# A change to a kernel

A Trainium2 kernel in Tile. Each change is traced through the code before it is run; then its result is given, and at the end why.

## The inputs

From the reference program:

~~~python
kernel_name = 'mk_seq_preln_d1_jaxref_r8_09df77'
_drawn_inputs = setup_inputs
def setup_inputs(seed: int=0):
    np.random.seed(seed)
    _w = jnp.asarray
    def _L0_attn_setup():
        import jax, jax.numpy as jnp
        import numpy as np
        HIDDEN = 512
        HEADS = 32
        D_K = HIDDEN // HEADS
        key = jax.random.key(seed)
        ks = jax.random.split(key, 5)
        scale = 1.0 / np.sqrt(HIDDEN)
        x = jax.random.normal(ks[0], (2, 256, HIDDEN), dtype=jnp.float32)
        w_q = jax.random.uniform(ks[1], (HIDDEN, HIDDEN), jnp.float32, -scale, scale)
        w_k = jax.random.uniform(ks[2], (HIDDEN, HIDDEN), jnp.float32, -scale, scale)
        w_v = jax.random.uniform(ks[3], (HIDDEN, HIDDEN), jnp.float32, -scale, scale)
        w_o = jax.random.uniform(ks[4], (HIDDEN, HIDDEN), jnp.float32, -scale, scale)
        return {'x': x, 'w_q': w_q, 'w_k': w_k, 'w_v': w_v, 'w_o': w_o}
    _L0_attn_in = _L0_attn_setup()
    def _L0_ffn_setup():
        import jax, jax.numpy as jnp
        import numpy as np
        import math
        SQRT7 = math.sqrt(7.0)
        EPS = 1e-05
        def int4_quant(x):
            beta = jnp.mean(jnp.abs(x), axis=-1, keepdims=True)
            x_q = jnp.clip(jnp.round(x * SQRT7 / (beta + EPS)), -8, 7)
            return x_q * (beta * SQRT7) / SQRT7
        def int8_quant(x):
            gamma = jnp.max(jnp.abs(x), axis=-1, keepdims=True)
            x_q = jnp.clip(jnp.round(x * 127.0 / (gamma + EPS)), -128, 127)
            return x_q * gamma / 127.0
        def bitlinear(x, w, scale):
            w_mean = jnp.mean(jnp.abs(w))
            w_q = jnp.clip(jnp.round(w / (w_mean + EPS)), -1.0, 1.0)
            w_eff = w_q * w_mean * scale
            return jnp.einsum('...i,oi->...o', x, w_eff)
        key = jax.random.key(seed)
        ks = jax.random.split(key, 4)
        H, I = (512, 1376)
        B, S = (2, 256)
        x = jax.random.normal(ks[0], (B, S, H), dtype=jnp.float32)
        w_gate = jax.random.uniform(ks[1], (I, H), jnp.float32, -1.0, 1.0) / np.sqrt(H)
        w_up = jax.random.uniform(ks[2], (I, H), jnp.float32, -1.0, 1.0) / np.sqrt(H)
        w_down = jax.random.uniform(ks[3], (H, I), jnp.float32, -1.0, 1.0) / np.sqrt(I)
        ones = jnp.ones((1,), jnp.float32)
        return {'x': x, 'w_gate': w_gate, 'w_up': w_up, 'w_down': w_down, 's_gate': ones, 's_up': ones, 's_down': ones}
    _L0_ffn_in = _L0_ffn_setup()
    _d = {'L0_attn_x': _L0_attn_in['x'], 'L0_attn_w_q': _L0_attn_in['w_q'], 'L0_attn_w_k': _L0_attn_in['w_k'], 'L0_attn_w_v': _L0_attn_in['w_v'], 'L0_attn_w_o': _L0_attn_in['w_o'], 'L0_ffn_w_gate': _L0_ffn_in['w_gate'], 'L0_ffn_w_up': _L0_ffn_in['w_up'], 'L0_ffn_w_down': _L0_ffn_in['w_down'], 'L0_ffn_s_gate': _L0_ffn_in['s_gate'], 'L0_ffn_s_up': _L0_ffn_in['s_up'], 'L0_ffn_s_down': _L0_ffn_in['s_down']}
    _x0 = _d['L0_attn_x']
    _d['L0_attn_x'] = jax.random.normal(jax.random.fold_in(jax.random.key(seed), 1), (2, 1024, 512), dtype=_x0.dtype)
    del _x0
    return _d
def setup_inputs(seed=0):
    import zlib
    import numpy as np
    out = dict(_drawn_inputs(seed))
    spreads = {}
    factors = {}
    for name, (base, spread) in spreads.items():
        noise = np.random.default_rng([zlib.crc32(name.encode()), seed]).standard_normal(out[name].shape)
        drawn = base * np.exp(spread * noise) if base else spread * noise
        out[name] = jnp.asarray(drawn.astype(out[name].dtype))
    for name, factor in factors.items():
        out[name] = (out[name] * factor).astype(out[name].dtype)
    return out
~~~

## The kernel

This version passes the check below. Parts that the changes do not touch are left out, as marked.

~~~python
import math
from collections import deque
from contextlib import ExitStack
import concourse.bass as bass
import concourse.tile as tile
from concourse import mybir
from concourse._compat import with_exitstack
from concourse.masks import make_identity
F32 = mybir.dt.float32
F32R = mybir.dt.float32r
BF16 = mybir.dt.bfloat16
FP8 = mybir.dt.float8e4
I32 = mybir.dt.int32
AF = mybir.ActivationFunctionType
ALU = mybir.AluOpType
AX = mybir.AxisListType
PSUM = bass.MemoryType.PSUM
DRAM = bass.MemoryType.DRAM
P = 128
SQRT7 = math.sqrt(7.0)
EPS = 1e-5
MAGIC = 1.5 * 2.0**23
RSQRT_SEED = 0x5F3759DF
SWAP16 = list(range(16, 32)) + list(range(16))
class Fillers:
    URGENT = 16
    WIDTH = {"proj": 4, "norm": 2, "ffn": 10, "back": 99}
    def __init__(self):
        self.now = self.slot = 0
        self.tasks = {kind: [] for kind in self.WIDTH}
        self.done = set()
        self.scores = 0
        self.held = []
        self.kind = "o"
    def add(self, name, gen, after=(), kind="proj", due=1e9):
        self.tasks[kind].append(
            {
                "name": name, "gen": gen, "after": set(after), "wake": 0, "take": False, "kind": "",
                "short": False, "due": due, "list": kind, "begun": False,
            }
        )
        self.tasks[kind].sort(key=lambda t: t["due"])
    def _bank(self):
        self.held = [x for x in self.held if x[1] is None or x[1] > self.now]
        kinds = [k for k, _ in self.held]
        if "o" not in kinds:
            return "o"
        return "s" if kinds.count("s") < self.scores else ""
    def _ready(self, task):
        if task["wake"] > self.now or not task["after"] <= self.done:
            return False
        return not task["take"] or self._bank()
    def _step(self, task):
        task["begun"] = True
        if task["take"]:
            task["take"] = False
            task["kind"] = self.kind = self._bank()
            self.held.append((task["kind"], None))
        try:
            what = next(task["gen"])
        except StopIteration:
            self.tasks[task["list"]].remove(task)
            self.done.add(task["name"])
            return 0.0
        if what[0] == "pe":
            return what[1]
        if what[0] == "gap":
            task["wake"] = self.now + what[1]
        elif what[0] == "take":
            task["take"] = True
            task["short"] = len(what) > 1
        else:
            task["short"] = False
            self.held.remove((task["kind"], None))
            self.held.append((task["kind"], self.now + 1))
        return 0.0
    def _candidates(self):
        proj, norm, ffn = (self.tasks[k][: self.WIDTH[k]] for k in ("proj", "norm", "ffn"))
        urgent = [t for t in proj if t["due"] - self.slot < self.URGENT]
        return urgent + norm + ffn + proj[len(urgent) :]
    def urgent(self):
        return any(t["due"] - self.slot < self.URGENT for t in self.tasks["proj"])
    def left(self):
        return any(self.tasks.values())
    def _back(self):
        for task in list(self.tasks["back"]):
            if self._ready(task):
                self._step(task)
        for kind in ("proj", "norm"):
            for task in self.tasks[kind][: self.WIDTH[kind]]:
                if not task["begun"] and self._ready(task):
                    self._step(task)
    def run(self, budget, short=False):
        self._back()
        while budget > 0:
            task = next((t for t in self._candidates() if self._ready(t) and t["short"] >= short), None)
            if task is None:
                break
            budget -= self._step(task)
        self.now += 1
        return budget
    def turn(self):
        self._back()
        for task in self._candidates():
            while task in self.tasks[task["list"]] and self._ready(task):
                if self._step(task):
                    break
        self.now += 1
    def ensure(self, *names):
        start = self.now
        while not set(names) <= self.done:
            self.run(1e9)
            assert self.now - start < 400, names
@with_exitstack
def kernel_body(
    ctx: ExitStack,
    tc: tile.TileContext,
    x: bass.AP,
    wqT: bass.AP,
    wkT: bass.AP,
    wvT: bass.AP,
    woT: bass.AP,
    wgT: bass.AP,
# ... lines 124 to 129 left out
):
    nc = tc.nc
    ctx.enter_context(tc.manual_schedule())
    B, S, H = x.shape
    I = wgT.shape[1]
    NT = S // P
    KC = H // P
    NG = H // P
    QB = 512
    NQ = S // QB
    TQ = QB // P
    FC = (I + P - 1) // P
    SCALE = 0.25
    LEAD = 2
    const = ctx.enter_context(tc.tile_pool(name="const", bufs=1))
    sb = ctx.enter_context(tc.tile_pool(name="sb", bufs=1))
    sp = ctx.enter_context(tc.tile_pool(name="sp", bufs=3))
    dram = ctx.enter_context(tc.tile_pool(name="dram", bufs=1, space=DRAM))
    ps_s = ctx.enter_context(tc.tile_pool(name="ps_s", bufs=3, space=PSUM))
    ps_a = ctx.enter_context(tc.tile_pool(name="ps_a", bufs=1, space=PSUM))
    ps_o = ctx.enter_context(tc.tile_pool(name="ps_o", bufs=1, space=PSUM))
    fill = Fillers()
    eye = sb.tile([P, 512], F32, tag="tmp", name="eye", bufs=3)[:, :P]
    make_identity(nc, eye)
    identb = const.tile([P, P], BF16, name="identb")
    nc.vector.tensor_copy(identb, eye)
    identr = const.tile([P, P], F32R, name="identr")
    nc.vector.tensor_copy(identr, eye)
    ident = identr.bitcast(F32)
    onesr = const.tile([P, P], F32R, name="onesr")
# ... lines 160 to 162 left out
    lowrow = const.tile([P, 1], F32, name="lowrow")
# ... lines 164 to 166 left out
    second = const.tile([P, 1], I32, name="second")
# ... lines 168 to 170 left out
    negmagic = const.tile([P, 1], F32, name="negmagic")
    nc.vector.memset(negmagic, -MAGIC)
    mcols = [const.tile([P, TQ, P], F32R, name=f"mcols{k}") for k in range(2)]
    vst = [const.tile([P, 2, 4, 4, 32], F32, name=f"vst{k}") for k in range(1)]
# ... lines 175 to 180 left out
    wscale = [const.tile([P, 1], F32, name=f"wscale{m}") for m in range(3)]
    wg = const.tile([P, KC, I], FP8, name="wg")
    wu = const.tile([P, KC, I], FP8, name="wu")
    wd = const.tile([P, FC, H], FP8, name="wd")
    def wide(name):
        return sb.tile([P, 512], F32, tag="wide", name=name, bufs=2)
    def scores_psum(name):
        return ps_s.tile([P, 2, QB], F32, tag="s", name=name)
    def spare(name, dtype=F32, cols=512):
        if fill.kind == "s":
            return ps_s.tile([P, 2 * cols], dtype, tag="s", name=name)[:, :cols]
        return ps_o.tile([P, cols], dtype, tag="o", name=name)
    def inverse_root(dst, var, k, name):
        a = sp.tile([P, k], F32, tag="ra", name=f"ra_{name}")
        t = sp.tile([P, k], F32, tag="rt", name=f"rt_{name}")
        y = sp.tile([P, k], F32, tag="ry", name=f"ry_{name}")
        nc.vector.tensor_scalar(a, var, EPS, None, ALU.add)
        nc.vector.tensor_scalar(
            t.bitcast(I32), a.bitcast(I32), 1, None, ALU.logical_shift_right
        )
        nc.vector.tensor_scalar(
            y.bitcast(I32), t.bitcast(I32), -1, RSQRT_SEED, ALU.mult, ALU.add
        )
        for i in range(3):
            nc.vector.tensor_tensor(t, y, y, ALU.mult)
            nc.vector.scalar_tensor_tensor(t, t, -0.5, a, ALU.mult, ALU.mult)
            nc.vector.scalar_tensor_tensor(dst if i == 2 else y, t, 1.5, y, ALU.add, ALU.mult)
    xnT = {}
    def norm_inputs(b, half, fast, need=()):
        tiles = range(4 * half, 4 * half + 4)
        xs = {}
        for t in tiles:
            xs[t] = sb.tile([P, H], F32, tag="x", name=f"x_{b}_{t}", bufs=4)
            nc.sync.dma_start(xs[t], x[b, t * P : (t + 1) * P, :])
        yield ("gap", 4)
        mv = sp.tile([P, 4, 2], F32, tag="mv1", name=f"mv1_{b}_{half}")
        for i, t in enumerate(tiles):
            st = sp.tile([P, 6], F32, tag="bn", name=f"bn1_{b}_{t}")
            nc.vector.bn_stats(st, xs[t])
            nc.vector.bn_aggr(mv[:, i, :], st)
            yield ("gap", 1)
        r = sp.tile([P, 4], F32, tag="rstd1", name=f"rstd1_{b}_{half}")
        inverse_root(r, mv[:, :, 1], 4, f"1_{b}_{half}")
        yield ("gap", 0)
        yield from done(need)
        xnT[b, half] = sb.tile([P, KC, QB], F32, tag=f"xnT{half}", name=f"xnT{b}_{half}")
        for i, t in enumerate(tiles):
            nc.vector.tensor_scalar(
                xs[t], xs[t], mv[:, i, 0:1], r[:, i : i + 1], ALU.subtract, ALU.mult
            )
            if not fast:
                yield ("gap", 1)
            yield ("take",)
            ps = spare(f"psx_{b}_{t}")
            for c in range(KC):
                nc.tensor.transpose(ps[:, c * P : (c + 1) * P], xs[t][:, c * P : (c + 1) * P], ident)
            nc.scalar.copy(
                xnT[b, half][:, :, i * P : (i + 1) * P], ps.rearrange("p (c t) -> p c t", c=KC)
            )
            yield ("give",)
            yield ("pe", 700.0)
    qD = {
        (b, g, h): dram.tile([2, 8 * 32, QB], F32, name=f"qD_{b}_{g}_{h}")
        for b in range(B)
        for g in range(NG)
        for h in range(NQ)
    }
    kD = {(b, g): dram.tile([8 * 32, S], F32, name=f"kD_{b}_{g}") for b in range(B) for g in range(NG)}
    vD = {
        (b, g, s): dram.tile([P, NT, P], F32, name=f"vD_{b}_{g}_{s}")
        for b in range(B)
        for g in range(NG)
        for s in range(2)
    }
    wt = {}
    def done(names):
        while not set(names) <= fill.done:
            yield ("gap", 1)
    def proj_weights(ap, g, name):
        w = sb.tile([P, KC, P], F32, tag="w", name=name, bufs=4)
        nc.sync.dma_start(
            w, ap.rearrange("(c p) e -> p c e", p=P)[:, :, g * P : (g + 1) * P]
        )
        return w
    def project_qk(b, g, which, h, have):
        if which == 1 and h == 1:
            w = wt.pop((b, g))
        else:
            w = proj_weights((wqT, wkT)[which], g, f"w{'qk'[which]}_{b}_{g}_{h}")
            if which == 1:
                wt[b, g] = w
            yield ("gap", 4)
        yield from done(have)
        yield ("take",)
        name = f"{'qk'[which]}_{b}_{g}_{h}"
        ps = spare(f"ps{name}")
        for c in range(KC):
            nc.tensor.matmul(
                ps, w[:, c, :], xnT[b, h][:, c, :], start=(c == 0), stop=(c == KC - 1)
            )
            if c < KC - 1:
                yield ("pe", 860.0)
        hi = sb.tile([P, QB], F32R, tag="hi", name=f"hi_{name}", bufs=2)
        lo = sb.tile([P, QB], F32R, tag="lo", name=f"lo_{name}", bufs=2)
        full = sb.tile([P, QB], F32, tag="full", name=f"full_{name}", bufs=1)
        nc.scalar.copy(full, ps)
        nc.gpsimd.tensor_copy(hi, full)
        nc.gpsimd.tensor_tensor(lo, full, hi.bitcast(F32), ALU.subtract)
        yield ("give",)
        yield ("pe", 860.0)
        yield ("gap", 3)
        for l, part in enumerate((hi, lo)):
            if which == 0:
                dst = qD[b, g, h][l].rearrange("(e a d) q -> a e d q", a=2, d=16)
                for a in range(2):
                    nc.sync.dma_start(dst[a], part.bitcast(F32))
            else:
                dst = kD[b, g].rearrange("(e l d) q -> l e d q", l=2, d=16)[l]
                nc.sync.dma_start(dst[:, :, h * QB : (h + 1) * QB], part.bitcast(F32))
            yield ("gap", 1)
    def doubled(w, s, name):
        d = sb.tile([P, 2, QB], F32, tag="e", name=name, bufs=4)[:, 0, :]
        d = d.rearrange("p (c r a d) -> p c r a d", c=KC, r=4, a=2)
        src = w.rearrange("p c (r s d) -> p c r s d", s=2, d=16)[:, :, :, s, :]
        for a in range(2):
            nc.gpsimd.tensor_copy(d[:, :, :, a, :], src)
        return d.rearrange("p c r a d -> p c (r a d)")
    def first_qk(n, which, h, w):
        b, hq, g, s = steps[n]
        name = f"{'qk'[which]}1_{n}_{h}"
        ps = spare(f"ps{name}")
        for c in range(KC):
            nc.tensor.matmul(
                ps, w[:, c, :], xnT[b, h][:, c, :], start=(c == 0), stop=(c == KC - 1)
            )
        if which == 0:
            qst[n] = [sb.tile([P, QB], F32R, tag="qst", name=f"qst_{n}_{l}", bufs=6) for l in range(2)]
            nc.scalar.copy(qst[n][0], ps)
            nc.vector.tensor_tensor(qst[n][1], ps, qst[n][0].bitcast(F32), ALU.subtract)
            return
        if h == 0:
            kst[n] = sb.tile([P, S], F32R, tag="kst", name=f"kst_{n}", bufs=3)
        hi = sb.tile([P, QB], F32R, tag="hi", name=f"hi_{name}", bufs=2)
        nc.scalar.copy(hi, ps)
        nc.vector.scalar_tensor_tensor(
            kst[n][:, h * QB : (h + 1) * QB], hi.bitcast(F32), lowrow, ps, ALU.mult, ALU.add
        )
    def step_k(n):
        b, _, g, s = steps[n]
        return kD[b, g].rearrange("(r s e) q -> s r e q", r=4, s=2)[s]
    def project_v(b, g, half, have):
        w = proj_weights(wvT, g, f"wv_{b}_{g}_{half}")
        yield ("gap", 4)
        yield from done(have)
        yield ("take",)
        ps = spare(f"psv_{b}_{g}_{half}")
        for i in range(4):
            for c in range(KC):
                nc.tensor.matmul(
                    ps[:, i * P : (i + 1) * P],
                    xnT[b, half][:, c, i * P : (i + 1) * P],
                    w[:, c, :],
                    start=(c == 0),
                    stop=(c == KC - 1),
                )
            if i < 3:
                yield ("pe", 940.0)
        v = vst[0]
        src = ps.rearrange("p (t r s d) -> p t r s d", t=4, r=4, s=2)
        for s in range(2):
            nc.scalar.copy(v[:, s, :, :, 16 * s : 16 * s + 16], src[:, :, :, s, :])
        for s in range(2):
            nc.gpsimd.dma_start(
                vD[b, g, s][:, 4 * half : 4 * half + 4, :],
                v[:, s].rearrange("p t r e -> p t (r e)"),
            )
        yield ("give",)
        yield ("pe", 940.0)
# ... lines 359 to 363 left out
    def load_k(n):
        kst[n] = sb.tile([P, S], F32R, tag="kst", name=f"kst_{n}", bufs=3)
        nc.sync.dma_start(kst[n].bitcast(F32), step_k(n))
    def load_q(n):
        b, h, g, s = steps[n]
        qst[n] = []
        for l in range(2):
            q = sb.tile([P, QB], F32R, tag="qst", name=f"qst_{n}_{l}", bufs=6)
            rows = qD[b, g, h][l].rearrange("(r s e) q -> s r e q", r=4, s=2)[s]
            nc.sync.dma_start(q.bitcast(F32), rows)
            qst[n].append(q)
    def load_v(n):
        b, h, g, s = steps[n]
        vt[n] = sb.tile([P, NT, 4, 32], F32, tag="v", name=f"v_{n}", bufs=2)
        nc.sync.dma_start(vt[n].rearrange("p t r e -> p (t r e)"), vD[b, g, s].rearrange("p t e -> p (t e)"))
    def max_tile(n, i, j):
        if i == 0 and n not in pm:
            pm[n] = sp.tile([P, TQ, 2, 4], F32, tag="pm", name=f"pm_{n}")
        return scores_psum(f"psm_{n}_{i}_{j}")
    def max_mm(n, i, j, ps, l):
        kh, t = divmod(i, TQ)
        for r in (2 * j, 2 * j + 1):
            rows = slice(32 * r, 32 * r + 32)
            nc.tensor.matmul(
                ps[:, r % 2, :],
                qst[n][l][rows, t * P : (t + 1) * P],
                kst[n][rows, kh * QB : (kh + 1) * QB],
                start=(l == 0),
                stop=(l == 1),
            )
    def max_reduce(n, i, j, ps):
        kh, t = divmod(i, TQ)
        nc.vector.tensor_reduce(pm[n][:, t, kh, 2 * j : 2 * j + 2], ps, AX.X, ALU.max, negate=True)
    def max_parts(n):
        m = sp.tile([P, TQ, 4], F32, tag="m", name=f"m_{n}")
        p = pm.pop(n)
        nc.vector.tensor_tensor(m, p[:, :, 0, :], p[:, :, 1, :], ALU.min)
        cols = mcols[n % 2].rearrange("p t (r c) -> p t r c", r=4)
        nc.vector.tensor_copy(cols[:, :, :, 0], m)
        nc.vector.tensor_tensor(cols[:, :, :, 1], m, cols[:, :, :, 0].bitcast(F32), ALU.subtract)
    def max_rows(n):
        ps = scores_psum(f"psn_{n}")[:, 0, :]
        for t in range(TQ):
            nc.tensor.matmul(
                ps[:, t * P : (t + 1) * P], mcols[n % 2][:, t, :], identr, start=True, stop=True
            )
        mrow[n] = sb.tile([P, QB], F32R, tag="mrow", name=f"mrow_{n}", bufs=2)
        nc.scalar.copy(mrow[n], ps)
    probs = {}
    def exp_mm(n, i, j, ps, l):
        for r in (2 * j, 2 * j + 1):
            rows = slice(32 * r, 32 * r + 32)
            if l < 2:
                left, right = kst[n][rows, i * P : (i + 1) * P], qst[n][l][rows, :]
            else:
                rows = slice(32 * r, 32 * r + 2)
                left, right = onesr[rows, :], mrow[n][rows, :]
            nc.tensor.matmul(ps[:, r % 2, :], left, right, start=(l == 0), stop=(l == 2))
    def exponentials(n, i, j, ps):
        e = sb.tile([P, 2, QB], F32, tag="e", name=f"e_{n}_{i}_{j}", bufs=4)
        nc.scalar.activation(e, ps, AF.Exp, scale=SCALE)
        probs.setdefault((n, i), {})[j] = e
# ... lines 426 to 438 left out
    acc, po, OT = {}, {}, {}
    def weigh_values(n, i):
        if i == 0:
            acc[n] = ps_a.tile([P, QB], F32, tag="a", name=f"pso_{n}")
# ... lines 443 to 451 left out
        if i == NT - 1:
            po[n] = sb.tile([P, QB], F32, tag="po", name=f"po_{n}", bufs=3)
            nc.scalar.copy(po[n], acc[n])
    def normalise(n):
        b, h, g, _ = steps[n]
        p0, p1 = po.pop(n - 1), po.pop(n)
        dD = dram.tile([4, 2, QB], F32, name=f"dD_{n}")
        rD = dram.tile([4, 2, QB], F32, name=f"rD_{n}")
# ... lines 460 to 464 left out
        den = sp.tile([P, k], F32, tag="den", name=f"den_{n}", bufs=2)
# ... lines 466 to 469 left out
        yield ("gap", 2)
        nc.sync.dma_start(bass.AP(rD.tensor, rD.offset, [[k, P], [1, k]]), den)
        yield ("gap", 3)
        rden = sb.tile([P, QB], F32, tag="rden", name=f"rden_{n}", bufs=1)
        nc.sync.dma_start(
            rden, bass.AP(rD.tensor, rD.offset, [[QB, 8], [0, 16], [1, QB]])
        )
        yield ("gap", 4)
        OT[b, h, g] = sb.tile([P, QB], F32, tag="OT", name=f"OT_{b}_{h}_{g}", bufs=5)
        nc.gpsimd.tensor_tensor(OT[b, h, g], p0, rden, ALU.mult)
    def normalise_last(n):
        b, h, g, _ = steps[n]
        p0, p1 = po.pop(n - 1), po.pop(n)
        den = sb.tile([P, QB], F32, tag="rden", name=f"den_{n}", bufs=1)
        nc.scalar.copy(den, acc.pop(n))
        ot = sb.tile([P, QB], F32, tag="OT", name=f"OT_{b}_{h}_{g}", bufs=5)
        for i in range(TQ):
            cols = slice(i * P, (i + 1) * P)
            nc.vector.copy_predicated(den[:, cols], second.to_broadcast([P, P]), p0[:, cols])
            nc.vector.copy_predicated(p0[:, cols], second.to_broadcast([P, P]), p1[:, cols])
            nc.vector.stream_shuffle(den[:, cols], den[:, cols], SWAP16)
            nc.vector.reciprocal(den[:, cols], den[:, cols])
            nc.vector.tensor_tensor(ot[:, cols], p0[:, cols], den[:, cols], ALU.mult)
        OT[b, h, g] = ot
    wo = []
    def load_wo():
        for g in range(NG):
            t = const.tile([P, H], F32, name=f"wo{g}")
            nc.sync.dma_start(t, woT[g * P : (g + 1) * P, :])
            wo.append(t)
        yield ("gap", 1)
    mats = (
        [
            (ap, [(c, n, P, min(512, I - n)) for c in range(KC) for n in range(0, I, 512)])
            for ap in (wgT, wuT)
        ]
        + [(wdT, [(c, 0, min(P, I - c * P), H) for c in range(FC)])]
    )
    wsum, whalf = {}, {}
    def load_raw(m, i, name):
        ap, parts = mats[m]
        c, n, rows, cols = parts[i]
        t = sb.tile([P, 512], F32, tag="raw", name=f"{name}{m}_{c}_{n}", bufs=4)
        nc.gpsimd.dma_start(t[:rows, :cols], ap[c * P : c * P + rows, n : n + cols])
        return t
    def weight_sums():
        for m in range(3):
            wsum[m] = const.tile([P, 12], F32, name=f"wsum{m}")
# ... lines 518 to 520 left out
        for k in range(len(todo) + 3):
            if k < len(todo):
                raw.append(load_raw(*todo[k], "raw"))
            if k >= 3:
                m, i = todo[k - 3]
                c, n, rows, cols = mats[m][1][i]
                junk = sb.tile([P, 512], BF16, tag="junk", name=f"junk{m}_{i}", bufs=1)
# ... lines 528 to 534 left out
    def weight_means():
        tot = sp.tile([P, 3], F32, tag="wtot", name="wtot")
# ... lines 537 to 539 left out
        ps = spare("pswm")
        nc.tensor.matmul(ps[:, 0:3], ones, tot, start=True, stop=True)
        mean = sp.tile([P, 3], F32, tag="wmean", name="wmean")
# ... lines 543 to 547 left out
        h = const.tile([P, 3, 2], F32, name="whalf")
# ... lines 549 to 551 left out
    def weight_quant(m):
# ... lines 553 to 556 left out
        for i, (c, n, rows, cols) in enumerate(parts):
            if i + 2 < len(parts):
                raw.append(load_raw(m, i + 2, "raws"))
            w = raw.popleft()[:rows, :cols]
            low = sb.tile([P, 512], BF16, tag="low", name=f"low{m}_{i}", bufs=2)[:rows, :cols]
            nc.gpsimd.tensor_scalar(low, w, h[:rows, m, 1:2], None, ALU.is_lt)
            yield ("gap", 1)
            nc.vector.scalar_tensor_tensor(
                (wg, wu, wd)[m][:rows, c, n : n + cols], w, h[:rows, m, 0:1], low, ALU.is_gt, ALU.subtract,
                saturate=False,
            )
            yield ("gap", 1)
    x2, stat = {}, {}
    def until(*what):
        while any(order >= 0 and f"{stage}_{order}" not in fill.done for stage, order in what):
            yield ("gap", 1)
    def output_proj(b, h, tiles):
        k = f"{b}_{h}_{tiles[0]}"
        w = len(tiles)
        xr = {}
        def residual(i):
            t = h * TQ + i
            xr[i] = wide(f"xr_{b}_{t}")
            nc.sync.dma_start(xr[i], x[b, t * P : (t + 1) * P, :])
        residual(tiles[0])
        mv = sp.tile([P, TQ, 2], F32, tag="mv2", name=f"mv2_{k}", bufs=3)[:, :w, :]
        for j, i in enumerate(tiles):
            if j + 1 < w:
                residual(tiles[j + 1])
            yield ("take",)
            ps = spare(f"psy_{b}_{h}_{i}")
            for g in range(NG):
                while (b, h, g) not in OT:
                    yield ("gap", 1)
                nc.tensor.matmul(
                    ps,
                    OT[b, h, g][:, i * P : (i + 1) * P],
                    wo[g],
                    start=(g == 0),
                    stop=(g == NG - 1),
                )
                if g < NG - 1:
                    yield ("pe", 860.0)
            yield from until(("ffn", (b * NQ + h) * TQ + i - 6))
            x2[b, h, i] = sb.tile([P, H], F32, tag="x2", name=f"x2_{b}_{h}_{i}", bufs=6)
            nc.vector.tensor_tensor(x2[b, h, i], ps, xr.pop(i), ALU.add)
            yield ("give",)
            yield ("pe", 860.0)
            st = sp.tile([P, 6], F32, tag="bn", name=f"bn2_{b}_{h}_{i}")
            nc.vector.bn_stats(st, x2[b, h, i])
            nc.vector.bn_aggr(mv[:, j, :], st)
        r, neg, dev, beta, a, c3, cg = (
            sp.tile([P, TQ], F32, tag=tag, name=f"{tag}_{k}", bufs=3)[:, :w]
            for tag in ("rstd2", "neg", "dev", "beta", "a4", "c3", "cg")
        )
        inverse_root(r, mv[:, :, 1], w, f"2_{k}")
        nc.vector.tensor_scalar(neg, mv[:, :, 0], -1.0, None, ALU.mult)
        yield ("gap", 1)
        for j, i in enumerate(tiles):
            junk = sb.tile([P, 512], BF16, tag="junk", name=f"junkx_{b}_{h}_{i}", bufs=1)
            nc.scalar.activation(
                junk, x2[b, h, i], AF.Abs, bias=neg[:, j : j + 1], accum_out=dev[:, j : j + 1]
            )
        yield ("gap", 1)
        nc.vector.scalar_tensor_tensor(beta, dev, 1.0 / H, r, ALU.mult, ALU.mult)
        nc.vector.tensor_scalar(a, beta, EPS, None, ALU.add)
        nc.vector.reciprocal(a, a)
        nc.vector.scalar_tensor_tensor(a, a, SQRT7, r, ALU.mult, ALU.mult)
        nc.vector.tensor_scalar(cg, beta, wscale[0], None, ALU.mult)
        nc.vector.tensor_tensor(cg, cg, cg, ALU.mult)
        nc.vector.scalar_tensor_tensor(c3, beta, wscale[1], cg, ALU.mult, ALU.mult)
        for j, i in enumerate(tiles):
            stat[b, h, i] = (mv[:, j, 0:1], a[:, j : j + 1], c3[:, j : j + 1])
    chunks = [(n, min(512, I - n)) for n in range(0, I, 512)]
    xqT, inter, iq = {}, {}, {}
    def ffn_input(b, h, i, last):
        k = f"{b}_{h}_{i}"
        order = (b * NQ + h) * TQ + i
        yield from until(("input", order - 1), ("product", order - 2))
        mean, a, _ = stat[b, h, i]
        xt = x2[b, h, i]
        xn = sb.tile([P, H], F32, tag="tmp", name=f"xn2_{k}", bufs=3)
        if last:
            nc.vector.tensor_scalar(xn, xt, mean, a, ALU.subtract, ALU.mult)
        else:
            nc.gpsimd.tensor_scalar(xn, xt, mean, a, ALU.subtract, ALU.mult)
            yield ("gap", 2)
        nc.vector.tensor_scalar(xn, xn, -8.0, 7.0, ALU.max, ALU.min)
        xq = sb.tile([P, H], BF16, tag="xq", name=f"xq_{k}", bufs=1)
        nc.vector.tensor_scalar(xq, xn, MAGIC, -MAGIC, ALU.add, ALU.add)
        if not last:
            yield ("gap", 1)
        yield ("take", "short")
        ps = spare(f"psxq_{k}", BF16, 1024)
        for c in range(KC):
            nc.tensor.transpose(ps[:, c * P : (c + 1) * P], xq[:, c * P : (c + 1) * P], identb)
        xqT[order] = sb.tile([P, KC, P], BF16, tag="xqT", name=f"xqT_{k}", bufs=2)
        nc.scalar.copy(xqT[order].rearrange("p c t -> p (c t)"), ps[:, : KC * P])
        yield ("give",)
        yield ("pe", 300.0)
        yield ("gap", 1)
    chunks = [(n, min(512, I - n)) for n in range(0, I, 512)]
    def ffn_product(b, h, i, last):
        k = f"{b}_{h}_{i}"
# ... lines 661 to 663 left out
        inter[order] = sb.tile([P, I], F32, tag="inter", name=f"inter_{k}", bufs=2)
        g2 = {}
        def product(name, w, n, size):
            ps = spare(name)[:, :size]
            for c in range(KC):
                nc.tensor.matmul(
                    ps, xT[:, c, :], w[:, c, n : n + size], start=(c == 0), stop=(c == KC - 1)
                )
            return ps
        def gate(j):
            n, size = chunks[j]
            yield ("take",)
            ps = product(f"pg_{k}_{n}", wg, n, size)
            g2[j] = sb.tile([P, 512], F32, tag="g2", name=f"g2_{k}_{n}", bufs=2)[:, :size]
            nc.scalar.activation(g2[j], ps, AF.Relu)
            if last:
                nc.scalar.activation(g2[j], g2[j], AF.Square)
            else:
                nc.gpsimd.tensor_tensor(g2[j], g2[j], g2[j], ALU.mult)
            yield ("give",)
            yield ("pe", 900.0)
        def up(j):
            n, size = chunks[j]
            yield ("take",)
            ps = product(f"pu_{k}_{n}", wu, n, size)
            nc.vector.tensor_tensor(inter[order][:, n : n + size], ps, g2.pop(j), ALU.mult)
            yield ("give",)
            yield ("pe", 900.0)
        for f, j in ((gate, 0), (gate, 1), (up, 0), (gate, 2), (up, 1), (up, 2)):
            yield from f(j)
    def ffn_output(b, h, i, last):
        k = f"{b}_{h}_{i}"
        t = h * TQ + i
        order = (b * NQ + h) * TQ + i
        yield from until(("product", order))
        c3 = stat[b, h, i][2]
        v = inter.pop(order)
        gm, d, f, cd = (
            sp.tile([P, 1], F32, tag=s, name=f"{s}_{k}", bufs=4) for s in ("gm", "d8", "f8", "cd")
        )
        nc.vector.tensor_reduce(gm, v, AX.X, ALU.max, apply_absolute_value=True)
        yield ("gap", 1)
        nc.vector.tensor_scalar(gm, gm, c3, None, ALU.mult)
        nc.vector.tensor_scalar(d, gm, EPS, None, ALU.add)
        nc.vector.reciprocal(d, d)
        nc.vector.tensor_scalar(f, d, 127.0, c3, ALU.mult, ALU.mult)
        nc.vector.tensor_scalar(cd, gm, 1.0 / 127.0, wscale[2], ALU.mult, ALU.mult)
        yield ("gap", 1)
        nc.vector.tensor_scalar(v, v, f, MAGIC, ALU.mult, ALU.add)
        yield ("gap", 1)
        iq = sb.tile([P, I], BF16, tag="iq", name=f"iq_{k}", bufs=2)
        nc.scalar.activation(iq, v, AF.Identity, bias=negmagic)
        fill.done.add(f"quant_{order}")
        yield ("gap", 1)
        yield from until(("down", order - 1))
        iqT = sb.tile([P, FC, P], BF16, tag="iqT", name=f"iqT_{k}", bufs=1)
        for first, end in ((0, 8), (8, FC)):
            yield ("take", "short")
            ps = spare(f"psiq_{k}_{first}", BF16, 1024)
            for c in range(first, end):
                rows = min(P, I - c * P)
                nc.tensor.transpose(
                    ps[:rows, (c - first) * P : (c - first + 1) * P], iq[:, c * P : c * P + rows], identb
                )
            full = min(end, I // P)
            nc.scalar.copy(
                iqT[:, first:full, :].rearrange("p c t -> p (c t)"), ps[:, : (full - first) * P]
            )
            if full < end:
# ... lines 733 to 738 left out
        py = spare(f"py_{k}")
# ... lines 740 to 747 left out
        y = sb.tile([P, H], F32, tag="tmp", name=f"y_{k}", bufs=3)
        nc.vector.scalar_tensor_tensor(y, py, cd, x2.pop((b, h, i)), ALU.mult, ALU.add)
        yield ("give",)
        yield ("pe", 700.0)
        yield ("gap", 2)
        nc.sync.dma_start(out[b, t * P : (t + 1) * P, :], y)
    def now(gen):
        for _ in gen:
            pass
    firsts = [norm_inputs(0, half, True) for half in range(2)]
    next(firsts[0])
    wk1 = proj_weights(wkT, 0, "wk1")
    wq1 = proj_weights(wqT, 0, "wq1")
    for k, ap in enumerate((s_gate, s_up, s_down)):
        t = const.tile([P, 1], F32, name=f"scale{k}")
        nc.sync.dma_start(t, ap.partition_broadcast(P))
        s_sb.append(t)
    early = [project_v(0, 0, half, ["ln_0_1"]) for half in range(2)]
    for gen in early:
        next(gen)
    next(firsts[1])
    w2 = {(s, k): doubled(w, s, f"w{'qk'[k]}2_{s}") for s in range(2) for k, w in ((1, wk1), (0, wq1))}
    for _ in range(5):
        next(firsts[0])
    fill.kind = "s"
    now(firsts[0])
    for _ in range(5):
        next(firsts[1])
    first_qk(0, 1, 0, w2[0, 1])
    first_qk(0, 0, 0, w2[0, 0])
    fill.kind = "o"
    def first(n, *which):
        for k, h in which:
            yield ("take",)
            first_qk(n, k, h, w2[n, k])
            yield ("give",)
            yield ("pe", 3440.0)
    def keep_keys():
        yield ("gap", 2)
        for n in range(2):
            nc.sync.dma_start(step_k(n), kst[n].bitcast(F32))
    def due_k(n):
        return NT * n - 5
    def due_v(n):
        return NT * n + 8
    first_step = {}
    for n, (b, h, g, s) in enumerate(steps):
        if s == 0:
            first_step[b, h, g] = n
    fill.add("ln_0_1", firsts[1], due=0)
    fill.add("first_0", first(0, (1, 1)), ["ln_0_1"], due=1)
    fill.add("first_1", first(1, (1, 0), (0, 0), (1, 1)), ["first_0"], due=2)
    for half in range(2):
        fill.add(f"v_0_0_{half}", early[half], due=3)
    fill.add("k_0_0_1", keep_keys(), ["first_1"], due=4)
    fill.done |= {"ln_0_0", "k_0_0_0", "q_0_0_0"}
    for b in range(B):
        if b:
            for half in range(2):
                need = [f"{k}_{b - 1}_{g}_{half}" for g in range(NG) for k in "kqv"]
                fill.add(
                    f"ln_{b}_{half}",
                    norm_inputs(b, half, False, need),
                    [f"ln_{b}_0"] if half else [f"k_{b - 1}_{NG - 2}_1"],
                    "norm",
                )
        have = [f"ln_{b}_{half}" for half in range(2)]
        for g in range(NG):
            n = first_step[b, 0, g]
            if b or g:
                fill.add(f"k_{b}_{g}_0", project_qk(b, g, 1, 0, have[:1]), due=due_k(n))
                fill.add(f"k_{b}_{g}_1", project_qk(b, g, 1, 1, have), [f"k_{b}_{g}_0"], due=due_k(n))
                fill.add(f"q_{b}_{g}_0", project_qk(b, g, 0, 0, have[:1]), due=due_k(n))
                for half in range(2):
                    fill.add(f"v_{b}_{g}_{half}", project_v(b, g, half, [have[half]]), due=due_v(n))
            fill.add(f"q_{b}_{g}_1", project_qk(b, g, 0, 1, have), due=due_k(first_step[b, 1, g]))
    LE = NT + LEAD
    NSTEP = len(steps)
    fill.add("sums", weight_sums(), ["first_1"], "back")
    fill.add("wo", load_wo(), ["sums"], "back")
    fill.add("means", weight_means(), ["sums"], "back")
    for m in range(3):
        fill.add(f"quant{m}", weight_quant(m), [f"quant{m - 1}"] if m else ["means"], "back")
    ffns = deque()
    for b in range(B):
        for h in range(NQ):
            last = b == B - 1 and h == NQ - 1
            ready = [f"norm_{b}_{h}_{g}" for g in range(NG - last)] + ["wo"]
            for tiles in ((0, 1), (2, 3)) if b == B - 1 else (tuple(range(TQ)),):
                name = f"out_{b}_{h}_{tiles[0]}"
                ffns.append((name, output_proj(b, h, tiles), ready, 0))
                for i in tiles:
                    order = (b * NQ + h) * TQ + i
                    quants = [f"quant{m}" for m in range(3)]
                    for stage, gen in (("input", ffn_input), ("product", ffn_product), ("ffn", ffn_output)):
                        after = [name] if stage == "input" else quants
                        due = 3 * order + {"input": 5, "product": 3, "ffn": 1}[stage]
                        ffns.append((f"{stage}_{order}", gen(b, h, i, last), after, due))
    def feed():
        while ffns and set(ffns[0][2]) <= fill.done | {ffns[0][2][0]}:
            name, gen, after, due = ffns.popleft()
            fill.add(name, gen, after, "ffn", due)
    SHARE, MORE = 1300.0, 1800.0
    left = 0.0
    for T in range(LE + NT * NSTEP + 1):
        fill.slot = T
        ne, ie = divmod(T - LE, NT)
        nm, im = divmod(T, NT)
        nw, iw = divmod(T - LE - 1, NT)
        fill.scores = int(T < LE - 1 or T >= NT * NSTEP)
        if (T + 5) % NT == 0 and 1 < (T + 5) // NT < NSTEP:
            n = (T + 5) // NT
            b, h, g, s = steps[n]
            fill.ensure(f"k_{b}_{g}_0", f"k_{b}_{g}_1", f"q_{b}_{g}_{h}")
            load_k(n)
            load_q(n)
        if (T - 8) % NT == 0 and 0 <= (T - 8) // NT < NSTEP:
            n = (T - 8) // NT
            b, h, g, s = steps[n]
            fill.ensure(f"v_{b}_{g}_0", f"v_{b}_{g}_1")
            load_v(n)
        if T in (TQ, NT):
            fill.ensure(f"first_{T // NT}")
        if im == 0 and 0 < nm <= NSTEP:
            max_parts(nm - 1)
        exps = [(ne, ie, j) for j in range(2)] if 0 <= ne < NSTEP else []
# ... lines 874 to 877 left out
        elif exps:
            scores(exps, [])
        if 0 <= nw < NSTEP:
            weigh_values(nw, iw)
            if iw == NT - 1 and nw % 2 and nw < NSTEP - 1:
                b, h, g, _ = steps[nw]
                fill.add(f"norm_{b}_{h}_{g}", normalise(nw), (), "back")
        feed()
        fill.run(100.0, short=True)
        if mixed:
            scores(exps[1:], maxs[1:])
        elif maxs:
            scores([], maxs)
        if im == 1 and 0 < nm <= NSTEP:
            max_rows(nm - 1)
        share = MORE if fill.urgent() else SHARE
        left = fill.run(min(share + left, share))
    fill.scores = 3
    normalise_last(NSTEP - 1)
    while ffns or fill.left():
        feed()
        fill.turn()
def kernel(
    L0_attn_x,
    L0_attn_w_q,
# ... lines 903 to 911 left out
):
    import numpy as np
    import concourse.bacc as bacc
    from concourse.bass_utils import run_bass_kernel_spmd
# ... lines 916 to 930 left out
    for name, a in given.items():
        a = np.ascontiguousarray(a)
        arrays[f"in_{name}"] = a
        args.append(
            nc.dram_tensor(f"in_{name}", a.shape, mybir.dt.from_np(a.dtype), kind="ExternalInput").ap()
        )
    shape = arrays["in_x"].shape
    args.append(nc.dram_tensor("out", shape, F32, kind="ExternalOutput").ap())
# ... lines 939 to 943 left out
~~~

## The check

Each version is built for the chip and then run in the instruction-level simulator with its race detector on. The run must end, and the outputs must be finite and agree with the reference within bounds. A version can fail by a data race, a semaphore race, a deadlock, NaN or inf, wrong values, a read of memory that it has not written, or a refusal by the build. The simulator fills memory that was never written with NaN and refuses most reads of bytes that still belong to an earlier tile. Tile gives a tile its slot at its first write; tiles of one tag take their slots in the order in which the code first writes them, while other ready work may be reordered; a deadlock over slots is found when the kernel is built.

## Change 1, to the kernel above

~~~diff
--- before.py
+++ after.py
@@ -27,6 +27,7 @@
     WIDTH = {"proj": 4, "norm": 2, "ffn": 10, "back": 99}
     def __init__(self):
         self.now = self.slot = 0
+        self.WIDTH = dict(self.WIDTH)
         self.tasks = {kind: [] for kind in self.WIDTH}
         self.done = set()
         self.scores = 0
@@ -73,6 +74,7 @@
             task["short"] = False
             self.held.remove((task["kind"], None))
             self.held.append((task["kind"], self.now + 1))
+            task["kind"] = ""
         return 0.0
     def _candidates(self):
         proj, norm, ffn = (self.tasks[k][: self.WIDTH[k]] for k in ("proj", "norm", "ffn"))
@@ -108,8 +110,19 @@
         self.now += 1
     def ensure(self, *names):
         start = self.now
+        tasks = [t for t in self.tasks["proj"] if t["name"] in names]
+        due = max((t["due"] for t in tasks), default=0)
         while not set(names) <= self.done:
-            self.run(1e9)
+            self._back()
+            task = 1
+            while task:
+                task = next(
+                    (t for t in self._candidates() if (t["due"] <= due and t["list"] == "proj" or t["kind"]) and self._ready(t)),
+                    None,
+                )
+                if task:
+                    self._step(task)
+            self.now += 1
             assert self.now - start < 400, names
 @with_exitstack
 def kernel_body(
@@ -211,7 +224,7 @@
         xs = {}
         for t in tiles:
             xs[t] = sb.tile([P, H], F32, tag="x", name=f"x_{b}_{t}", bufs=4)
-            nc.sync.dma_start(xs[t], x[b, t * P : (t + 1) * P, :])
+            (nc.scalar if fast and t % 2 else nc.sync).dma_start(xs[t], x[b, t * P : (t + 1) * P, :])
         yield ("gap", 4)
         mv = sp.tile([P, 4, 2], F32, tag="mv1", name=f"mv1_{b}_{half}")
         for i, t in enumerate(tiles):
@@ -234,9 +247,11 @@
             ps = spare(f"psx_{b}_{t}")
             for c in range(KC):
                 nc.tensor.transpose(ps[:, c * P : (c + 1) * P], xs[t][:, c * P : (c + 1) * P], ident)
-            nc.scalar.copy(
-                xnT[b, half][:, :, i * P : (i + 1) * P], ps.rearrange("p (c t) -> p c t", c=KC)
-            )
+            dst = xnT[b, half][:, :, i * P : (i + 1) * P]
+            if fast and half == 0 and i % 2:
+                nc.vector.tensor_copy(dst, ps.rearrange("p (c t) -> p c t", c=KC))
+            else:
+                nc.scalar.copy(dst, ps.rearrange("p (c t) -> p c t", c=KC))
             yield ("give",)
             yield ("pe", 700.0)
     qD = {
@@ -329,8 +344,11 @@
         b, _, g, s = steps[n]
         return kD[b, g].rearrange("(r s e) q -> s r e q", r=4, s=2)[s]
     def project_v(b, g, half, have):
-        w = proj_weights(wvT, g, f"wv_{b}_{g}_{half}")
-        yield ("gap", 4)
+        if half:
+            w = wt.pop((b, g, "v"))
+        else:
+            w = wt[b, g, "v"] = proj_weights(wvT, g, f"wv_{b}_{g}")
+            yield ("gap", 4)
         yield from done(have)
         yield ("take",)
         ps = spare(f"psv_{b}_{g}_{half}")
@@ -483,14 +501,18 @@
         den = sb.tile([P, QB], F32, tag="rden", name=f"den_{n}", bufs=1)
         nc.scalar.copy(den, acc.pop(n))
         ot = sb.tile([P, QB], F32, tag="OT", name=f"OT_{b}_{h}_{g}", bufs=5)
+        OT[b, h, g] = ot
         for i in range(TQ):
+            if i == 2:
+                yield from done([f"out_{b}_{h}_0"])
             cols = slice(i * P, (i + 1) * P)
             nc.vector.copy_predicated(den[:, cols], second.to_broadcast([P, P]), p0[:, cols])
             nc.vector.copy_predicated(p0[:, cols], second.to_broadcast([P, P]), p1[:, cols])
             nc.vector.stream_shuffle(den[:, cols], den[:, cols], SWAP16)
             nc.vector.reciprocal(den[:, cols], den[:, cols])
             nc.vector.tensor_tensor(ot[:, cols], p0[:, cols], den[:, cols], ALU.mult)
-        OT[b, h, g] = ot
+            fill.done.add(f"tokens_{i}")
+            yield ("gap", 1)
     wo = []
     def load_wo():
         for g in range(NG):
@@ -570,7 +592,7 @@
     def until(*what):
         while any(order >= 0 and f"{stage}_{order}" not in fill.done for stage, order in what):
             yield ("gap", 1)
-    def output_proj(b, h, tiles):
+    def output_proj(b, h, tiles, last):
         k = f"{b}_{h}_{tiles[0]}"
         w = len(tiles)
         xr = {}
@@ -588,6 +610,8 @@
             for g in range(NG):
                 while (b, h, g) not in OT:
                     yield ("gap", 1)
+                if last and g == NG - 1:
+                    yield from done([f"tokens_{i}"])
                 nc.tensor.matmul(
                     ps,
                     OT[b, h, g][:, i * P : (i + 1) * P],
@@ -636,10 +660,9 @@
         mean, a, _ = stat[b, h, i]
         xt = x2[b, h, i]
         xn = sb.tile([P, H], F32, tag="tmp", name=f"xn2_{k}", bufs=3)
-        if last:
-            nc.vector.tensor_scalar(xn, xt, mean, a, ALU.subtract, ALU.mult)
-        else:
-            nc.gpsimd.tensor_scalar(xn, xt, mean, a, ALU.subtract, ALU.mult)
+        first = last and i == 0
+        (nc.vector if first else nc.gpsimd).tensor_scalar(xn, xt, mean, a, ALU.subtract, ALU.mult)
+        if not first:
             yield ("gap", 2)
         nc.vector.tensor_scalar(xn, xn, -8.0, 7.0, ALU.max, ALU.min)
         xq = sb.tile([P, H], BF16, tag="xq", name=f"xq_{k}", bufs=1)
@@ -702,15 +725,20 @@
             sp.tile([P, 1], F32, tag=s, name=f"{s}_{k}", bufs=4) for s in ("gm", "d8", "f8", "cd")
         )
         nc.vector.tensor_reduce(gm, v, AX.X, ALU.max, apply_absolute_value=True)
-        yield ("gap", 1)
+        if not last:
+            yield ("gap", 1)
         nc.vector.tensor_scalar(gm, gm, c3, None, ALU.mult)
         nc.vector.tensor_scalar(d, gm, EPS, None, ALU.add)
         nc.vector.reciprocal(d, d)
         nc.vector.tensor_scalar(f, d, 127.0, c3, ALU.mult, ALU.mult)
-        nc.vector.tensor_scalar(cd, gm, 1.0 / 127.0, wscale[2], ALU.mult, ALU.mult)
-        yield ("gap", 1)
+        if not last:
+            nc.vector.tensor_scalar(cd, gm, 1.0 / 127.0, wscale[2], ALU.mult, ALU.mult)
+            yield ("gap", 1)
         nc.vector.tensor_scalar(v, v, f, MAGIC, ALU.mult, ALU.add)
-        yield ("gap", 1)
+        if last:
+            nc.vector.tensor_scalar(cd, gm, 1.0 / 127.0, wscale[2], ALU.mult, ALU.mult)
+        else:
+            yield ("gap", 1)
         iq = sb.tile([P, I], BF16, tag="iq", name=f"iq_{k}", bufs=2)
         nc.scalar.activation(iq, v, AF.Identity, bias=negmagic)
         fill.done.add(f"quant_{order}")
@@ -763,8 +791,7 @@
         nc.sync.dma_start(t, ap.partition_broadcast(P))
         s_sb.append(t)
     early = [project_v(0, 0, half, ["ln_0_1"]) for half in range(2)]
-    for gen in early:
-        next(gen)
+    next(early[0])
     next(firsts[1])
     w2 = {(s, k): doubled(w, s, f"w{'qk'[k]}2_{s}") for s in range(2) for k, w in ((1, wk1), (0, wq1))}
     for _ in range(5):
@@ -798,7 +825,7 @@
     fill.add("first_0", first(0, (1, 1)), ["ln_0_1"], due=1)
     fill.add("first_1", first(1, (1, 0), (0, 0), (1, 1)), ["first_0"], due=2)
     for half in range(2):
-        fill.add(f"v_0_0_{half}", early[half], due=3)
+        fill.add(f"v_0_0_{half}", early[half], ["v_0_0_0"] if half else [], due=3)
     fill.add("k_0_0_1", keep_keys(), ["first_1"], due=4)
     fill.done |= {"ln_0_0", "k_0_0_0", "q_0_0_0"}
     for b in range(B):
@@ -819,7 +846,12 @@
                 fill.add(f"k_{b}_{g}_1", project_qk(b, g, 1, 1, have), [f"k_{b}_{g}_0"], due=due_k(n))
                 fill.add(f"q_{b}_{g}_0", project_qk(b, g, 0, 0, have[:1]), due=due_k(n))
                 for half in range(2):
-                    fill.add(f"v_{b}_{g}_{half}", project_v(b, g, half, [have[half]]), due=due_v(n))
+                    fill.add(
+                        f"v_{b}_{g}_{half}",
+                        project_v(b, g, half, [have[half]]),
+                        [f"v_{b}_{g}_0"] if half else [],
+                        due=due_v(n),
+                    )
             fill.add(f"q_{b}_{g}_1", project_qk(b, g, 0, 1, have), due=due_k(first_step[b, 1, g]))
     LE = NT + LEAD
     NSTEP = len(steps)
@@ -835,7 +867,8 @@
             ready = [f"norm_{b}_{h}_{g}" for g in range(NG - last)] + ["wo"]
             for tiles in ((0, 1), (2, 3)) if b == B - 1 else (tuple(range(TQ)),):
                 name = f"out_{b}_{h}_{tiles[0]}"
-                ffns.append((name, output_proj(b, h, tiles), ready, 0))
+                ffns.append((name, output_proj(b, h, tiles, last), ready, 0))
+                ready = ready + [name]
                 for i in tiles:
                     order = (b * NQ + h) * TQ + i
                     quants = [f"quant{m}" for m in range(3)]
@@ -844,13 +877,14 @@
                         due = 3 * order + {"input": 5, "product": 3, "ffn": 1}[stage]
                         ffns.append((f"{stage}_{order}", gen(b, h, i, last), after, due))
     def feed():
-        while ffns and set(ffns[0][2]) <= fill.done | {ffns[0][2][0]}:
+        while ffns and all(a in fill.done or a[:3] in ("out", "qua") for a in ffns[0][2]):
             name, gen, after, due = ffns.popleft()
             fill.add(name, gen, after, "ffn", due)
     SHARE, MORE = 1300.0, 1800.0
     left = 0.0
     for T in range(LE + NT * NSTEP + 1):
         fill.slot = T
+        fill.WIDTH["proj"] = 4 if "first_1" in fill.done else 7
         ne, ie = divmod(T - LE, NT)
         nm, im = divmod(T, NT)
         nw, iw = divmod(T - LE - 1, NT)
@@ -893,7 +927,7 @@
         share = MORE if fill.urgent() else SHARE
         left = fill.run(min(share + left, share))
     fill.scores = 3
-    normalise_last(NSTEP - 1)
+    fill.add("norm_last", normalise_last(NSTEP - 1), (), "back")
     while ffns or fill.left():
         feed()
         fill.turn()
~~~

### Trace

**1. Hunks in diff order.**
- `Fillers`: `WIDTH` becomes per instance; `task["kind"]` is cleared on give.
- `ensure`: steps only proj tasks with `due` up to the wanted one, or tasks holding a bank.
- `norm_inputs`: odd x loads (tag `x`, 4 slots) go on the scalar queue when `fast`; odd evacuations of half 0 go to vector.
- `project_v`: one weight (tag `w`, 4 slots) for both halves, through `wt[b, g, "v"]`.
- `normalise_last`: becomes a generator with `tokens_i`; `output_proj` gains `last`.
- `ffn_input`/`ffn_output`: engine and order of `xn` and `cd`.
- Setup: one `next(early[0])`; new `after` lists for v; `ready + [name]`; `feed` condition; width 7 until `first_1`; `norm_last` is a back task.

**2. Kind and width.** `task["kind"]` is read at give, in `held.remove((task["kind"], None))`, before the clear. Each next take sets it again in `_step` through `_bank()`. `spare` reads `fill.kind`, which `_step` sets just before the generator resumes at its take. Closed.

**3. Can `ensure` hit its assertion?** At T=4 it wants `first_0`, due 1; `ln_0_1` is in the proj list with due 0, so both move. At T=8 the v ensure has due 3, which covers ln, first_0, first_1 and v. For batch 1, `k_1_0_*` needs `ln_1_*`, which is in the norm list and moves in `ensure` only while it holds a bank. If `steps` runs b, h, g, s, as the first-step use suggests, the due slot is 16*8-5=123. `ln_1_1` needs `q_0_3_1`, due 107, so about 16 slots remain for four 700 steps, and norm precedes ffn in `_candidates`. That is enough on the printed budgets. A holder of the only steady bank could also wait in `until(("ffn", order - 6))`. That is possible only if the ffns fall far behind; `ensure` now helps them less, so this stays a small risk. The new `ready + [name]` delays the second out task, which lowers it.

**4. v weights.** `early[0]` runs to its gap and stores `wt[0, 0, "v"]`. `early[1]` now begins fresh after `v_0_0_0` and pops that key. Every other half 1 has `[f"v_{b}_{g}_0"]` in `after`, so the key exists. The tile is filled by `proj_weights` before the first matmul.

Could five `w` tiles be live? At width 4 each live weight belongs to one window task or to its adjacent partner, so at most four. At width 7 the order is ln, first_0, first_1, v000, v001, k001, k010, k011, q010, v010, v011, k020, k021, q020. `wk1` and `wq1` are finished with after `doubled`. At T=8 `ensure` may remove the first five, so k020 enters with wk01, wq01, wv01 live: four in all. A fifth, q020, needs k001 and k010 also removed in that T. Its due of 27 is not urgent, and k011 and q010 come before it in the candidates. T=9 restores width 4. Closed as far as the printed budgets go.

**5. Scalar-queue loads: a cycle over slots?** `next(firsts[1])` is emitted before `now(firsts[0])`. Tile x_0_4 to x_0_7 need the slots of x_0_0 to x_0_3, whose last readers are the transposes emitted later. x_0_5 and x_0_7 are on the scalar queue, ahead of `nc.scalar.copy(dst, ...)` for i=0. The DMA page of the Trainium skill states that a DMA's semaphore wait sits on the issuing sequencer, so if emission order is kept the scalar copies wait behind these loads.

With `fill.kind = "s"`, `spare` uses tag `s` with 3 slots. Transposes i=0, 1, 2 need no evacuation. Transposes i=1 release x_0_1, so x_0_5 can start. x_0_7 needs the transposes of i=3, which need a fourth score slot.
- If that slot had to be psx_0_0's or psx_0_2's, its reader is a scalar copy behind x_0_7, and the cycle would close.
- psx_0_1 is read by `nc.vector.tensor_copy` (i % 2), and nothing on vector waits for scalar: it normalises tile 1, copies psx_0_1, then normalises tiles 2 and 3.

A slot is given at the first write, so psx_0_3 can take the one vector has freed. Then i=3 transposes, x_0_3 is released, x_0_7 starts and the scalar copies follow. The cycle opens under slot-at-first-write from a free pool, and would remain under strict rotation. Left open as the chief risk.

The sync queue carries x_0_4 and x_0_6 last, after the weights, scales and wv, so nothing needed by half 0 is behind them.

**6. Vector evacuation.** The new `tensor_copy` reads fp32 PSUM with one PSUM input and writes SBUF, legal by the PSUM page of the skill. Score tiles are `[P, 1024]` fp32 (two banks), so scalar and vector read different banks. The destination slices of `xnT` are disjoint. Closed.

**7. Last normalisation.** `OT[b, h, g] = ot` is published before any write. `output_proj` with `last` and g=3 waits for `tokens_{i}`, which is added after that column block's write.
- Trip i=0: the block is written, `tokens_0` is set, and tile 0's g=3 matmul follows.
- Trip i=2: it waits for `out_1_1_0`, which needs only tokens 0 and 1.
- `out_1_1_2` then uses tokens 2 and 3.

There is no circular wait. `out_1_1_0` may hold bank o while waiting, but `fill.scores` becomes 3 at the tail and the other tasks use `s`. `den` takes tag `rden` with one slot; norm_1_1_2, added near T=250, has gaps of 19 runs in all and two runs occur per T, so its use precedes T=266. Closed.

**8. Feed.** Out tasks now enter only when their norms and `wo` are done. Input waits for its out through `after`, and product and output wait for the quants through `after` in `_ready`. Entering the list before the quants end therefore reads no unquantised weight. Statistics have three slots per tag; the fourth batch writes x2 only after ffn_4, when orders 0 to 3 have finished with the first batch. Closed.

**9. FFN edits.** `cd` depends on `gm`, complete before it in both orders, and only its place moves. `py` consumes `cd` later; part of that code is left out, but the printed consumer `scalar_tensor_tensor(y, py, cd, ...)` is after both. `xn` on gpsimd has SBUF operands only and is the path already used for non-last tiles.

**10. Weighing.** No data race, unwritten read or wrong value was found. The riskiest access is the scalar-queue load of x_0_7 into x_0_3's slot; what opens it is `nc.vector.tensor_copy(dst, ...)`, which frees psx_0_1 without scalar. The leading alternative is a slot deadlock there, followed by an `ensure` stall. A pass is forecast with that reservation.

Verdict before the run: it passes the check (chance of passing: 66 in 100).

### Result

The version passed the check. It also gave the right result on a Trainium2 chip.

## Why change 1 passed

A near version deadlocked:

~~~text
DeadlockException: Deadlock detected!
Tile wk_1_0_0_1711 (needed by I-1712, InstDMACopy from kernel.py::264) is waiting for a slot of tag 'w' of pool 'sb' (bufs=4); all of that tag's slots are held by wq_0_0_1_992, wq_0_1_1_1326, wq_0_2_1_1571, wq_0_3_1_1626.
Tile psm_4_0_0_1936 (needed by I-1941, InstMatmult from kernel.py::393) is waiting for a slot of tag 's' of pool 'ps_s' (bufs=3); all of that tag's slots are held by pse_2_6_1_1935, psm_3_7_0_1886, psm_4_0_1_1912.
If the tiles on a line above must be live at the same time, raise bufs= for their tag or give some of them another tag.
  line 961, in kernel: with tile.TileContext(nc) as tc:
~~~

From that version to this one (the hunks that bear on the fault; 6 others are left out):

~~~diff
--- before.py
+++ after.py
@@ -25,7 +25,8 @@
 class Fillers:
     URGENT = 16
-    WIDTH = {"proj": 6, "norm": 2, "ffn": 10, "back": 99}
+    WIDTH = {"proj": 4, "norm": 2, "ffn": 10, "back": 99}
     def __init__(self):
         self.now = self.slot = 0
+        self.WIDTH = dict(self.WIDTH)
         self.tasks = {kind: [] for kind in self.WIDTH}
         self.done = set()
@@ -110,6 +111,17 @@
     def ensure(self, *names):
         start = self.now
+        tasks = [t for t in self.tasks["proj"] if t["name"] in names]
+        due = max((t["due"] for t in tasks), default=0)
         while not set(names) <= self.done:
-            self.run(1e9)
+            self._back()
+            task = 1
+            while task:
+                task = next(
+                    (t for t in self._candidates() if (t["due"] <= due and t["list"] == "proj" or t["kind"]) and self._ready(t)),
+                    None,
+                )
+                if task:
+                    self._step(task)
+            self.now += 1
             assert self.now - start < 400, names
 @with_exitstack
@@ -872,4 +885,5 @@
     for T in range(LE + NT * NSTEP + 1):
         fill.slot = T
+        fill.WIDTH["proj"] = 4 if "first_1" in fill.done else 7
         ne, ie = divmod(T - LE, NT)
         nm, im = divmod(T, NT)
~~~

The tag `w` has four slots. `project_qk` loads its weight on its first step, before `yield from done(have)`, so a task that was merely begun already holds a slot. `_back` begins every ready unbegun task in `self.tasks[kind][: self.WIDTH[kind]]`. The code therefore caps live weights through the window.

In the near version the `proj` window is 6. Once little besides the four `q_0_g_1` tasks stands ahead of batch 1, `k_1_0_0` falls inside it. The message shows this: `wk_1_0_0` waits while `wq_0_0_1`, `wq_0_1_1`, `wq_0_2_1`, `wq_0_3_1` hold all four slots. Their releasing matmuls are likely behind `psm_4_0_0` on the tensor queue. That tile waits for an `s` slot, and the blocked sync load likely closes the ring; the message does not print the middle links.

Here the window is 4 after `first_1`, so those four fill it and `k_1_0_0` stays out until one finishes. The early 7 is safe because `ln_0_1`, `first_0`, `first_1` and `k_0_0_1` load no `w` tile, v shares one weight per pair and k's partner reuses its own. The new `ensure` likely helps: the old `self.run(1e9)` stepped any ready candidate, pulling projections forward; no run separates the two edits. `WIDTH` 4 also stood in the kernel before the change.

The trace in hindsight. Step 4 decided it: it counted live `w` tiles at width 4 and 7 and found four, exactly the limit the near version broke by a fifth.

False: step 1, "steps only proj tasks", and step 3, "moves in `ensure` only while it holds a bank". `ensure` also calls `self._back()`, which steps ready back tasks and gives unbegun proj and norm tasks their first step. For the same reason step 4's remark that `q_0_2_0` is not urgent and comes later in the candidates proves nothing: `_back` begins a ready task inside the window whatever its due, so only the window keeps its weight out. No conclusion changes.

Step 5's chief risk, the scalar-queue load of x_0_7, is settled for this build by the pass; strict rotation is not run. Step 3's assertion risk is settled too. Step 8's claim that ffn_4 follows orders 0 to 3, and step 9's use of `cd`, rest partly on left-out lines.

To carry over. When a change alters how many generator tasks may be begun at once, count the tiles each holds from its first step against the tag's `bufs`, especially where one-weight tasks line up, as the four `q_0_g_1` do before batch 1.
